# A change to a kernel

A Trainium2 kernel in raw Bass for eight cores. Each change is traced through the code before it is run; then its result is given, and at the end why.

## The inputs

From the reference program:

~~~python
kernel_name = 'mk_seq_preln_d1_jaxref_1024_4ea94b'
def setup_inputs(seed: int = 0):
    np.random.seed(seed)
    _w = jnp.asarray
    def _L0_attn_setup():
        import jax, jax.numpy as jnp
        import numpy as np
        B, T, D = (2, 2048, 1024)
        H = 16
        HD = D // H
        DL = 512
        NR = 64
        EPS = 1.1920929e-07
        def _rms_norm(x, w):
            ms = jnp.mean(jnp.square(x), axis=-1, keepdims=True)
            return x * jax.lax.rsqrt(ms + EPS) * w
        key = jax.random.key(seed)
        ks = jax.random.split(key, 10)
        s = 0.02
        return {'x': jax.random.normal(ks[0], (B, T, D), dtype=jnp.float32), 'W_DQ': jax.random.normal(ks[1], (DL, HD), dtype=jnp.float32) * s, 'W_UQ': jax.random.normal(ks[2], (HD, DL), dtype=jnp.float32) * s, 'W_DKV': jax.random.normal(ks[3], (2 * DL, HD), dtype=jnp.float32) * s, 'W_UKV': jax.random.normal(ks[4], (2 * HD, 2 * DL), dtype=jnp.float32) * s, 'W_QR': jax.random.normal(ks[5], (NR, HD), dtype=jnp.float32) * s, 'W_KR': jax.random.normal(ks[6], (NR, HD), dtype=jnp.float32) * s, 'W_O': jax.random.normal(ks[7], (HD, HD), dtype=jnp.float32) * s, 'q_norm_w': jnp.ones((HD,), dtype=jnp.float32), 'k_norm_w': jnp.ones((HD,), dtype=jnp.float32)}
    _L0_attn_in = _L0_attn_setup()
    def _L0_ffn_setup():
        import jax, jax.numpy as jnp
        import numpy as np
        N_EMBD = 1024
        N_STATE = 4096
        key = jax.random.key(seed)
        k_x, k_w1, k_b1, k_w2, k_b2 = jax.random.split(key, 5)
        x = jax.random.normal(k_x, (4, 2048, N_EMBD), dtype=jnp.float32)
        w1 = jax.random.normal(k_w1, (N_EMBD, N_STATE), dtype=jnp.float32) * (1.0 / np.sqrt(N_EMBD))
        b1 = jax.random.normal(k_b1, (N_STATE,), dtype=jnp.float32) * 0.02
        w2 = jax.random.normal(k_w2, (N_STATE, N_EMBD), dtype=jnp.float32) * (1.0 / np.sqrt(N_STATE))
        b2 = jax.random.normal(k_b2, (N_EMBD,), dtype=jnp.float32) * 0.02
        return {'x': x, 'w1': w1, 'b1': b1, 'w2': w2, 'b2': b2}
    _L0_ffn_in = _L0_ffn_setup()
    _d = {
        "L0_attn_x": _L0_attn_in["x"],
        "L0_attn_W_DQ": _L0_attn_in["W_DQ"],
        "L0_attn_W_UQ": _L0_attn_in["W_UQ"],
        "L0_attn_W_DKV": _L0_attn_in["W_DKV"],
        "L0_attn_W_UKV": _L0_attn_in["W_UKV"],
        "L0_attn_W_QR": _L0_attn_in["W_QR"],
        "L0_attn_W_KR": _L0_attn_in["W_KR"],
        "L0_attn_W_O": _L0_attn_in["W_O"],
        "L0_attn_q_norm_w": _L0_attn_in["q_norm_w"],
        "L0_attn_k_norm_w": _L0_attn_in["k_norm_w"],
        "L0_ffn_w1": _L0_ffn_in["w1"],
        "L0_ffn_b1": _L0_ffn_in["b1"],
        "L0_ffn_w2": _L0_ffn_in["w2"],
        "L0_ffn_b2": _L0_ffn_in["b2"],
    }
    _x0 = _d["L0_attn_x"]
    _d["L0_attn_x"] = jax.random.normal(jax.random.fold_in(jax.random.key(seed), 1), (32, 2048, 1024), dtype=_x0.dtype)
    del _x0
    return _d
~~~

## The kernel

This version passes the check below. Parts that the changes do not touch are left out, as marked.

~~~python
import numpy as np
import concourse.bass as bass
import concourse.mybir as mybir
from concourse.bass_utils import run_bass_kernel_spmd
from contextlib import ExitStack
F32 = mybir.dt.float32
BF16 = mybir.dt.bfloat16
AF = mybir.ActivationFunctionType
ALU = mybir.AluOpType
AX = mybir.AxisListType
B, T, D = 4, 2048, 1024
FF = 4096
H = 16
HD = 64
DL = 512
NFC = D // 128
NHC = FF // 128
NB = T // 512
NW = B * NB
NT = NW * 4
NPAIR = H // 2
NP = NW * NPAIR
NSLOT = NP * 4
LAG = 6
# ... lines 25 to 28 left out
NEG_BIG = -1e30
# ... lines 30 to 36 left out
def steps_in(gs):
    ns = qb_of(gs // 4) + 1 if 0 <= gs < NSLOT else 0
    m = (gs - LAG) // 4
    nk = qb_of(m) + 1 if 0 <= m < NP else 0
    return ns, nk, max(ns, nk, 1)
# ... lines 42 to 45 left out
def schedule():
    late = []
    first = 0
    q = 64
    evict = None
    stores = []
    credit = fill = 0.0
    for gs in range(-32, END):
        ns, nk, steps = steps_in(gs)
        m, part = divmod(gs - LAG, 4)
        w, s = divmod(gs, 32)
        combine = [("keys",) + e for e in keys_at(gs)]
        for i in range(steps):
            if i < ns:
                yield "score", gs, i
            if evict is not None:
                yield ("evict",) + evict
                stores.append([evict, 3])
                evict = None
            if i < nk:
# ... lines 66 to 77 stand in the diff
                    if q % 16 == 0:
                        evict = first - 1, q // 16 - 1
                    more = 0
                    if combine:
                        yield combine.pop(0)
                        more = 1
            for e in stores:
                e[1] -= 1
            while stores and stores[0][1] == 0:
                yield ("store",) + stores.pop(0)[0]
        for e in combine:
# ... lines 89 to 99 stand in the diff
                if q % 16 == 0:
                    evict = first - 1, q // 16 - 1
            for e, _ in stores:
                yield ("store",) + e
            stores = []
            for hc in range(NHC):
                if w > 0:
# ... lines 107 to 120 stand in the diff
            yield "evict", first - 1, q // 16
            yield "store", first - 1, q // 16
def context_slots():
    ends = {}
    done = []
    for kind, a, k in schedule():
        if kind == "context" and k == 4 * qb_of(a) + 3:
            done.append(a)
        if kind == "slot":
            ends[a] = done
            done = []
    return ends
CTX_IN = context_slots()
def tile_at(g, k):
    w, s = divmod(g, 32)
    tc, r = divmod(s - k, 4)
    if r == 0 and 0 <= tc < 4 and w + 1 < NW:
        yield (w + 1) * 4 + tc
def scaled_at(g, k):
    w, s = divmod(g, 32)
    if 0 <= s - BURST - 1 - k < 4 and 0 < w + 1 < NW:
        yield (w + 1) * 4 + s - BURST - 1 - k
# ... lines 143 to 149 stand in the diff
    x_in = nc.dram_tensor("x", [B, T, D], F32, kind="ExternalInput").ap()
    wdq_d = nc.dram_tensor("WDQ", [DL, HD], F32, kind="ExternalInput").ap()
# ... lines 152 to 154 left out
    wqr_d = nc.dram_tensor("WQR", [HD, HD], F32, kind="ExternalInput").ap()
    wkr_d = nc.dram_tensor("WKR", [HD, HD], F32, kind="ExternalInput").ap()
    wo_d = nc.dram_tensor("WO", [HD, HD], F32, kind="ExternalInput").ap()
    qw_d = nc.dram_tensor("QNW", [HD], F32, kind="ExternalInput").ap()
    kw_d = nc.dram_tensor("KNW", [HD], F32, kind="ExternalInput").ap()
    w1_d = nc.dram_tensor("W1", [D, FF], F32, kind="ExternalInput").ap()
    b1_d = nc.dram_tensor("B1", [FF], F32, kind="ExternalInput").ap()
    w2_d = nc.dram_tensor("W2", [FF, D], F32, kind="ExternalInput").ap()
    b2_d = nc.dram_tensor("B2", [D], F32, kind="ExternalInput").ap()
    y_out = nc.dram_tensor("y", [B, T, D], F32, kind="ExternalOutput").ap()
    x2s = nc.dram_tensor("x2s", [B * T, D], F32, kind="Internal").ap()
    k_s = nc.dram_tensor("k_s", [B, NPAIR, 128, T], BF16, kind="Internal").ap()
    v_s = nc.dram_tensor("v_s", [B, NPAIR, 128, 16, 128], BF16, kind="Internal").ap()
    w1_s = nc.dram_tensor("w1_s", [8, 128, NFC, 512], BF16, kind="Internal").ap()
    w2_s = nc.dram_tensor("w2_s", [8, 128, 16, 256], BF16, kind="Internal").ap()
    es = ExitStack()
    with es:
# ... lines 172 to 181 left out
        c_lneps = sb("c_lneps", [128, 1])
# ... lines 183 to 188 left out
        b2r = sb("b2r", [128, D], BF16)
        ps_s = ps("ps_s", [128, 1024])
        ps_t = ps("ps_t", [128, 1024])
        ps_f = ps("ps_f", [128, 1024])
        ps_pv = ps("ps_pv", [128, 512])
        ps_l = ps("ps_l", [128, 512])
        def sem(name):
            return nc.alloc_semaphore(name)
        def sems(name, k):
            return [nc.alloc_semaphore(f"{name}{i}") for i in range(k)]
        d_w = sem("d_w")
        d_b = sem("d_b")
        po_chain = sem("po_chain")
# ... lines 202 to 209 stand in the diff
        ac_rstd = sem("ac_rstd")
# ... lines 211 to 221 stand in the diff
        ac_rs = sem("ac_rs")
        po_xq = sem("po_xq")
        po_xk = sem("po_xk")
        d_xq = sems("d_xq", 2)
        d_xk = sems("d_xk", 4)
        d_vs = sems("d_vs", 2)
        ac_vt = sem("ac_vt")
        ac_k3 = sem("ac_k3")
        d_ks = sem("d_ks")
        d_kl = sems("d_kl", 4)
        d_vl = sems("d_vl", 2)
# ... lines 233 to 237 left out
        d_mr = sems("d_mr", 2)
        pe_t = sem("pe_t")
# ... lines 240 to 248 left out
        d_x2 = sems("d_x2", 3)
# ... lines 250 to 252 left out
        pe_h = sem("pe_h")
# ... lines 254 to 258 left out
        with ExitStack() as su:
# ... lines 260 to 278 left out
            b2_raw = tb("b2_raw", [128, D])
            b2_hi = tb("b2_hi", [128, D], BF16)
# ... lines 281 to 285 left out
        hT = sb("hT", [128, NHC * 512], BF16)
        with ExitStack() as att:
# ... lines 288 to 297 stand in the diff
            mv2 = [asb(f"mv2{i}", [128, 2], F32) for i in range(2)]
            lnv2 = [asb(f"lnv2{i}", [128, 1], F32) for i in range(2)]
            rstd2 = [asb(f"rstd2{i}", [128, 1], F32) for i in range(2)]
            x2T = asb("x2T", [128, NFC * 512])
            wst = [asb(f"wst{i}", [128, 4096]) for i in range(RING)]
            xr = [asb(f"xr{i}", [128, D], F32) for i in range(4)]
            k_sb = [asb(f"k_sb{i}", [128, T]) for i in range(4)]
# ... lines 305 to 309 left out
            xln = [asb(f"xln{i}", [128, D], F32) for i in range(2)]
# ... lines 311 to 313 left out
            kst = asb("kst", [128, 1024])
# ... lines 315 to 333 left out
        def sq_half(nt, r):
            if nt < 4:
# ... lines 336 to 346 stand in the diff
            g.memset(tri_q[:], 0.0).then_inc(po_chain, 1)
            g.memset(tri_k[:], 0.0).then_inc(po_chain, 1)
            g.memset(aux_w[:], 0.0).then_inc(po_chain, 1)
            g.wait_ge(po_chain, 4)
            g.affine_select(out=id_f[:], in_=id_f[:], compare_op=ALU.not_equal,
                            fill=1.0, base=0, pattern=[[-1, 128]],
                            channel_multiplier=1).then_inc(po_set, 1)
            g.affine_select(out=tri_q[:], in_=tri_q[:], compare_op=ALU.is_ge,
                            fill=NEG_BIG, base=0, pattern=[[-1, 128]],
                            channel_multiplier=1).then_inc(po_set, 1)
            g.affine_select(out=tri_k[:], in_=tri_k[:], compare_op=ALU.is_ge,
                            fill=NEG_BIG, base=0, pattern=[[1, 128]],
                            channel_multiplier=-1).then_inc(po_set, 1)
            g.wait_ge(po_set, 3)
            g.memset(aux_w[0:2, :], -1.0).then_inc(po_set, 1)
            g.memset(aux_w[HD:HD + 2, :], -1.0).then_inc(po_set, 1)
            g.wait_ge(po_set, 5)
            g.memset(ones_w[:], 1.0).then_inc(po_set, 1)
            g.memset(c_lneps[:], LN_EPS).then_inc(po_set, 1)
# ... lines 366 to 381 left out
            def load_x(n):
                w, tc = divmod(n, 4)
                b, qb = divmod(w, NB)
                t0 = qb * 512 + tc * 128
                dst, there, _ = x_tile(n)
                g.dma_start(out=dst[:], in_=x_in[b, t0:t0 + 128, :]).then_inc(there, 16)
            def load_xp(n):
                w, p = divmod(n, NPAIR)
                b, qb = divmod(w, NB)
                if n >= 3:
                    g.wait_ge(d_x2[n % 3], 16 * (n // 3))
# ... lines 393 to 396 left out
            def residual(n):
# ... lines 398 to 403 left out
                g.dma_start(out=x2s[w * 512:(w + 1) * 512, p * 128:(p + 1) * 128
                                    ].rearrange("(c k) f -> k c f", k=128),
                            in_=xp[n % 3][:].rearrange("p (c f) -> p c f", f=128)
                            ).then_inc(d_x2[n % 3], 16)
            def normalise(n):
                src, there, count = x_tile(n)
                g.wait_ge(there, count)
# ... lines 411 to 418 stand in the diff
                g.wait_ge(ac_rstd2, j + 1)
                if j >= 2:
# ... lines 421 to 427 stand in the diff
                if c >= RING:
                    g.wait_ge(d_sc[c % RING], 16 * (c // RING))
                    g.wait_ge(*consumed(c - RING))
                if c < 8:
                    src = w1_d[:, c * 512:(c + 1) * 512]
                    ne = 512
                else:
                    qr, half = divmod(c - 8, 2)
                    src = w2_d[half * 2048:(half + 1) * 2048, qr * 256:(qr + 1) * 256]
# ... lines 437 to 440 left out
            def scale(nt):
                wn, tc = divmod(nt, 4)
                g.wait_ge(ac_rs, scales_of(wn, tc))
                if nt >= 2:
                    g.wait_ge(d_xq[nt % 2], 16 * (nt // 2))
                g.wait_ge(d_xt[tc], 16 * (wn + 1))
                xh_h = xh[nt % 4][:].rearrange("p (h f) -> p h f", f=HD)
                rs_h = rs[:, tc * 32:(tc + 1) * 32].rearrange("p (h k) -> p h k", k=2)
                g.tensor_tensor(out=xq[nt % 2][:].rearrange("p (h f) -> p h f", f=HD),
                                in0=xh_h, in1=rs_h[:, :, 0:1].to_broadcast([128, H, HD]),
                                op=ALU.mult).then_inc(po_xq, 1)
                g.wait_ge(po_xq, nt + 1)
# ... lines 453 to 460 stand in the diff
                if kind == "first" and k % 4 == 1 and gs == 0:
                    cast_weights(k // 4 - 1 + RING)
# ... lines 463 to 472 left out
                for nt in tile_at(gs, 1):
                    normalise(nt)
                    if 2 <= nt and nt + 2 < NT:
                        g.wait_ge(po_xh, nt + 1)
# ... lines 477 to 483 left out
            for i in range(4):
                g.wait_ge(d_o[i], 16 * NW)
        def sync_program(sy):
            sy.dma_start(out=wdq_t[:].rearrange("p (c f) -> p c f", f=HD),
                         in_=wdq_d.rearrange("(c p) f -> p c f", p=128)).then_inc(d_w, 16)
            sy.dma_start(out=wuq_t[:], in_=wuq_d).then_inc(d_w, 16)
# ... lines 490 to 498 stand in the diff
                         ).then_inc(d_w, 16)
            sy.dma_start(out=b1_raw[:], in_=b1_d.rearrange("(c p) -> c p", p=128)
                         ).then_inc(d_b, 16)
            for r in range(4):
                sy.dma_start(out=b2_raw[32 * r:32 * r + 1, :],
                             in_=b2_d.rearrange("(o f) -> o f", o=1)).then_inc(d_b, 16)
            def tile_of(dst, tc):
                return dst[:].rearrange("p (c q) -> p c q", q=512)[:, :, tc * 128:(tc + 1) * 128]
            def x_transpose(n, dst):
                sy.wait_ge(po_xh, n + 1)
                sy.dma_start_transpose(out=dst, in_=xh[n % 4][:]).then_inc(d_xt[n % 4], 16)
            def store_weights(c):
                dst = w1_s[c] if c < 8 else w2_s[c - 8]
# ... lines 512 to 533 left out
            def scaled_transposes(nt):
                wn, tc = divmod(nt, 4)
                sy.wait_ge(po_xq, nt + 1)
                if wn >= 2:
                    sy.wait_ge(ac_ex, units_before(32 * (wn - 1)))
# ... lines 539 to 541 left out
                if wn > 0:
                    sy.wait_ge(ac_k3, 4 * wn)
# ... lines 544 to 552 left out
            def store(w, qr):
                b, qb = divmod(w, NB)
                sy.wait_ge(dv_y, 4 * w + qr + 1)
                sy.dma_start(out=y_out[b, qb * 512:(qb + 1) * 512, qr * 256:(qr + 1) * 256
# ... lines 557 to 562 stand in the diff
                if kind == "second" and k % 8 == 0 and gs == 0:
                    store_weights(8 + k // 8)
                if kind == "project" and k == 3:
                    store_values(gs)
                if kind == "scale":
                    scaled_transposes(gs)
                if kind == "first" and k % 4 == 1:
                    load_weights(16 * gs + k // 4 - 1 + RING)
                if kind == "second" and k % 8 == 2:
                    load_weights(16 * gs + 8 + k // 8 - 1 + RING)
                if kind == "store":
# ... lines 574 to 579 stand in the diff
                n, qt = divmod(gs, 4)
                if 1 <= n <= NP and qt == 0:
# ... lines 582 to 595 left out
                for nt in tile_at(gs, 3):
                    wn, tc = divmod(nt, 4)
                    if wn > 0:
# ... lines 599 to 622 stand in the diff
                    b, qb = divmod(wn, NB)
                    i = p // 2
# ... lines 625 to 631 stand in the diff
            wdq_c = wdq_t[:].rearrange("p (c f) -> p c f", f=HD)
            wdkv_c = wdkv_t[:].rearrange("p (c f) -> p c f", f=HD)
            t.wait_ge(d_w, 9 * 16)
            t.wait_ge(po_set, POSET)
# ... lines 636 to 639 left out
            t.transpose(su_a[0:HD, 320:384], wo_t[:], id_f[0:HD, 0:HD]).then_inc(pe_su, 1)
# ... lines 641 to 644 left out
            t.wait_ge(dv_su, 2)
# ... lines 646 to 666 left out
            t.wait_ge(d_b, 5 * 16)
            t.transpose(su_b[:, 640:640 + NHC], b1_raw[:], id_f[0:NHC, 0:NHC])
            t.wait_ge(dv_su, 4)
            t.matmul(su_b[0:HD, 512:576], wkr_t[:], t1_t[:], start=True, stop=True
                     ).then_inc(pe_su, 1)
            t.wait_ge(dv_su, 5)
            taken = None
            projected = None
            def ring_bank():
                if taken is not None:
                    t.wait_ge(*taken)
                return ps_t
            def score_unit(gs, ci):
                n, qt = divmod(gs, 4)
                w, p = divmod(n, NPAIR)
                qb = w % NB
# ... lines 683 to 689 stand in the diff
                if u >= 1:
                    t.wait_ge(dv_s, u)
                if projected is not None:
                    t.wait_ge(*projected)
                for hi in range(2):
# ... lines 695 to 739 left out
            def context(m, kb):
# ... lines 741 to 754 left out
                for hi in range(2):
                    i = t.matmul(ps_l[hi * HD:(hi + 1) * HD, q0:512], ones_w[:],
                                 p_t[tb_n % 4][:, hi * 512 + q0:(hi + 1) * 512],
                                 start=(kb == 0), stop=(kb == last))
                i.then_inc(pe_pv, 1)
            def project(nt, r):
                wn, tc = divmod(nt, 4)
                if r == 0:
# ... lines 763 to 780 stand in the diff
                for j in range(2):
                    c0 = (p0 + j) * 512
                    t.matmul(bank[:, j * 512:(j + 1) * 512], a_bd[:], xkT[:, c0:c0 + 512],
                             start=True, stop=False)
                    i = t.matmul(bank[:, j * 512:(j + 1) * 512], b_bd[:], xT[:, c0:c0 + 512],
                                 start=False, stop=True)
                i.then_inc(pe_t, 1)
            def first_layer(w, hc):
                k = w * NHC + hc
                c = 16 * w + hc // 4
                bank = (ps_f, ps_t)[hc % 4 // 2][:, hc % 2 * 512:(hc % 2 + 1) * 512]
                if hc == 0:
                    for i in range(2):
                        t.wait_ge(d_x2t[i], 16 * (2 * w + 2))
# ... lines 795 to 807 left out
                i.then_inc(pe_h, 1)
            def second_layer(w, q):
                qr, part = divmod(q, 16)
                c = 16 * w + 8 + q // 8
# ... lines 812 to 818 stand in the diff
                    if qr > 0:
                        t.wait_ge(dv_y, 4 * w + qr)
                    for j in range(2):
                        r0 = j * HD
                        t.matmul(ps_f[:, j * 512:(j + 1) * 512], bias_w[r0:r0 + HD, :],
# ... lines 824 to 835 left out
            for kind, a, k in schedule():
                if kind == "score":
                    score_unit(a, k)
                    projected = None
# ... lines 840 to 845 stand in the diff
                elif kind == "context":
                    context(a, k)
                elif kind == "first":
                    first_layer(a, k)
                    taken = ac_h, a * NHC + k + 1
                elif kind == "second":
                    second_layer(a, k)
                elif kind == "keys":
                    keys(a, k)
                    taken = ac_k3, 4 * a + k // 2 + 1
        def dve_program(v):
# ... lines 857 to 873 stand in the diff
            v.tensor_copy(wuqT[:], su_a[:, 0:256])
            v.tensor_copy(wqrT[:], su_a[0:HD, 256:320])
            v.tensor_copy(woT[:], su_a[0:HD, 320:384]).then_inc(dv_su, 1)
            v.wait_ge(pe_su, 2)
            v.tensor_copy(wukvT[:], su_b[:, :]).then_inc(dv_su, 1)
            v.wait_ge(pe_su, 3)
            v.wait_ge(d_w, 9 * 16)
# ... lines 881 to 889 left out
            i.then_inc(dv_su, 1)
            v.wait_ge(pe_su, 4)
            v.wait_ge(po_set, POSET)
# ... lines 893 to 901 left out
            i.then_inc(dv_su, 1)
            v.wait_ge(pe_su, 5)
            for r0 in (0, HD):
# ... lines 905 to 932 stand in the diff
                if m > 0:
# ... lines 934 to 946 left out
            def divide(m):
                v.wait_ge(ac_rl, m + 1)
                if m >= 2:
# ... lines 950 to 955 stand in the diff
                    n, qt = divmod(a, 4)
# ... lines 957 to 977 left out
                elif kind == "slot":
                    if summed is not None:
                        divide(summed)
                        summed = None
                    if 0 <= a < NSLOT and a % 4 == 3:
# ... lines 983 to 992 stand in the diff
                elif kind == "project" and k % 2 == 1:
                    v.wait_ge(ac_vt, 4 * a + k + 1)
# ... lines 995 to 997 left out
                    half = sq_half(a, k)
# ... lines 999 to 1004 stand in the diff
                    for j in range(2):
                        i = v.tensor_tensor(out=xr[k][:, j * 512:(j + 1) * 512],
                                            in0=ps_f[:, j * 512:(j + 1) * 512],
                                            in1=xr[k][:, j * 512:(j + 1) * 512], op=ALU.add)
                    i.then_inc(dv_y, 1)
        def act_program(a):
            def ln_rstd(n):
# ... lines 1012 to 1028 stand in the diff
                a.activation(out=rstd2[j % 2][:], in_=lnv2[j % 2][:], func=AF.Exp, scale=-0.5
                             ).then_inc(ac_rstd2, 1)
# ... lines 1031 to 1037 stand in the diff
                            in_=k_s[b, p, :, 0:512 * (qb + 1)]).then_inc(d_kl[n % 4], 16)
            def load_v(n):
                w, p = divmod(n, NPAIR)
# ... lines 1041 to 1049 left out
            def exp_block(m, kb, unit):
                q0 = max(0, kb - 4 * qb_of(m)) * 128
                tb_n = units_before(4 * m) + kb
                a.wait_ge(pe_t, unit + 1)
                if tb_n >= 4:
                    a.wait_ge(pe_pv, tb_n - 3)
                a.activation(
                    out=p_t[tb_n % 4][:].rearrange("p (h q) -> p h q", q=512)[:, :, q0:512],
                    in_=ps_t[:].rearrange("p (h q) -> p h q", q=512)[:, :, q0:512],
                    func=AF.Exp).then_inc(ac_ex, 1)
            def projected(nt, r):
                a.wait_ge(pe_pj, 4 * nt + r + 1)
                before = 2 * nt + r // 2 - (1 if nt < 4 else 0)
                if r % 2 == 0 and before > 0:
# ... lines 1064 to 1070 stand in the diff
                    in_=src[:, :, :, 0:128], func=AF.Square)
                a.activation(
                    out=vtok[nt % 2][:, r * 256:(r + 1) * 256].rearrange(
                        "p (j h e) -> p h j e", h=2, e=64),
                    in_=src[:, :, :, 128:192], func=AF.Copy).then_inc(ac_vt, 1)
            def rms(wn, t0, nt):
                c = slice(t0 * 32, (t0 + nt) * 32)
                n = scales_of(wn, t0 + nt - 1)
                a.wait_ge(dv_ms, 8 * wn + 2 * (t0 + nt))
                if wn > 0:
                    a.wait_ge(po_xk, 4 * wn)
                a.activation(out=lnr[:, c], in_=ms[:, c], func=AF.Ln, bias=c_rmseps[:],
                             scale=1.0 / HD).then_inc(ac_lnr, 1)
                a.wait_ge(ac_lnr, n)
                a.activation(out=rs[:, c], in_=lnr[:, c], func=AF.Exp, scale=-0.5
                             ).then_inc(ac_rs, 1)
# ... lines 1087 to 1095 stand in the diff
                if m > 0:
                    a.wait_ge(dv_cx, m)
# ... lines 1098 to 1103 stand in the diff
                    exp_block(b, k, ring)
                    ring += 1
                elif kind == "context" and k == 4 * qb_of(b) + 3:
                    inverse_sum(b)
# ... lines 1108 to 1125 stand in the diff
                elif kind == "project":
                    projected(b, k)
                elif kind == "scale":
                    rms(0, b, 1)
                elif kind == "first":
                    bank = (ps_f, ps_t)[k % 4 // 2]
                    c0 = k % 2 * 512
                    a.wait_ge(pe_h, b * NHC + k + 1)
                    if k == 0 and b > 0:
                        a.wait_ge(pe_y, 8 * b)
                    a.activation(out=hT[:, k * 512:(k + 1) * 512], in_=bank[:, c0:c0 + 512],
                                 func=AF.Gelu, bias=b1col[:, k:k + 1]).then_inc(ac_h, 1)
# ... lines 1138 to 1169 left out
~~~

## The check

Each version is built for the chip and then run in the instruction-level simulator with its race detector on. The run must end, and the outputs must be finite and agree with the reference within bounds. A version can fail by a data race, a semaphore race, a deadlock, NaN or inf, wrong values, a read of memory that it has not written, or a refusal by the build. The simulator fills memory that was never written with NaN and refuses most reads of bytes that still belong to an earlier tile.

## Change 1, to the kernel above

~~~diff
--- before.py
+++ after.py
@@ -66,12 +66,13 @@
                 yield "block", m, part * nk + i
                 late.append((m, part * nk + i))
             credit = min(credit + fill, 4)
+            last = 64 if first < NW - 1 else 32
             if len(late) > 2 or (late and nk == 0):
                 while len(late) > 1 or (late and nk == 0):
                     yield ("context",) + late.pop(0)
             else:
-                more = 1 if combine and q < 64 else 0
-                while evict is None and q < 64 and (credit >= 1 or more):
+                more = 1 if combine and q < last else 0
+                while evict is None and q < last and (credit >= 1 or more):
                     yield "second", first - 1, q
                     credit -= 1
                     q += 1
@@ -89,11 +90,18 @@
             yield e
         yield "slot", gs, 0
         if s == BURST:
+            if w == NW:
+                for e, _ in stores:
+                    yield ("store",) + e
+                stores = []
+                yield "tail", 0, 0
             while q < 64 or evict is not None:
                 if evict is not None:
                     yield ("evict",) + evict
                     stores.append([evict, 0])
                     evict = None
+                    if w == NW and q < 64:
+                        yield "tail", 1, 0
                     continue
                 yield "second", first - 1, q
                 q += 1
@@ -107,14 +115,16 @@
                     yield "first", first, hc
                 if hc % 2 == 1 and w + 1 < NW:
                     yield "project", (w + 1) * 4 + hc // 8, hc // 2 % 4
-                if hc % 8 == 7 and w < 0:
-                    yield "scale", hc // 8, 0
+                if hc % 8 == 1 and hc > 8 and w < 0:
+                    yield "scale", hc // 8 - 1, 0
+            if w < 0:
+                yield "scale", 3, 0
             if w > 0:
                 first += 1
                 q = 0
                 credit = 0.0
-                steps = sum(steps_in(g)[2] for g in range(gs + 1, gs + 33))
-                fill = (66 if first < NW - 1 else 44) / steps
+                steps = sum(steps_in(g)[2] for g in range(gs + 1, min(gs + 33, NSLOT + LAG)))
+                fill = (66 if first < NW - 1 else 34) / max(steps, 1)
     for q in range(64):
         yield "second", first - 1, q
         if q % 16 == 15:
@@ -143,7 +153,7 @@
 def ffn_tile_at(g, k):
     w, s = divmod(g, 32)
     tc, r = divmod(s - 9 - k, 2)
-    if r == 0 and 0 <= tc < 4 and w > 0:
+    if r == 0 and 0 <= tc < 4 and 0 < w < NW:
         yield w - 1, tc
 def build_program():
     nc = bass.Bass("TRN2", target_bir_lowering=False)
@@ -202,8 +212,10 @@
         po_set = sem("po_set")
         pe_su = sem("pe_su")
         dv_su = sem("dv_su")
+        ac_b2 = sem("ac_b2")
+        dv_k0 = sem("dv_k0")
         d_x = sems("d_x", 2)
-        d_x0 = sems("d_x0", 2)
+        d_x0 = sems("d_xfirst", 4)
         dv_bs = sem("dv_bs")
         dv_bn = sem("dv_bn")
         ac_lnv = sem("ac_lnv")
@@ -211,11 +223,12 @@
         po_xh = sem("po_xh")
         d_xt = sems("d_xt", 4)
         d_x2l = sems("d_x2l", 2)
+        d_xe = sems("d_xlast", 2)
         dv_bs2 = sem("dv_bs2")
         dv_bn2 = sem("dv_bn2")
         ac_lnv2 = sem("ac_lnv2")
         ac_rstd2 = sem("ac_rstd2")
-        po_x2h = sem("po_x2h")
+        x2_h = sem("x2_h")
         d_x2t = sems("d_x2t", 2)
         dv_ms = sem("dv_ms")
         ac_lnr = sem("ac_lnr")
@@ -288,10 +301,10 @@
             def asb(name, shape, dt=BF16):
                 return att.enter_context(nc.sbuf_tensor(name, shape, dt))
             xh = [asb(f"xh{i}", [128, D]) for i in range(4)]
-            bst = [asb(f"bst{i}", [128, 12], F32) for i in range(2)]
-            mv = [asb(f"mv{i}", [128, 2], F32) for i in range(2)]
-            lnv = [asb(f"lnv{i}", [128, 1], F32) for i in range(2)]
-            rstd = [asb(f"rstd{i}", [128, 1], F32) for i in range(2)]
+            bst = [asb(f"bst{i}", [128, 12], F32) for i in range(4)]
+            mv = [asb(f"mv{i}", [128, 2], F32) for i in range(4)]
+            lnv = [asb(f"lnv{i}", [128, 1], F32) for i in range(4)]
+            rstd = [asb(f"rstd{i}", [128, 1], F32) for i in range(4)]
             xl2 = [asb(f"xl2{i}", [128, D], F32) for i in range(2)]
             x2h = [asb(f"x2h{i}", [128, D]) for i in range(2)]
             bst2 = [asb(f"bst2{i}", [128, 12], F32) for i in range(2)]
@@ -336,11 +349,23 @@
                 return x2T[:, r // 2 * 1024:(r // 2 + 1) * 1024]
             return sq[:]
         def x_tile(n):
-            if n in (2, 3):
-                return xl2[n - 2], d_x0[n - 2], 16
-            return xln[n % 2], d_x[n % 2], 16 * (n // 2 + 1 - (1 if n > 3 else 0))
+            if n < 4:
+                return (xln[0], xln[1], xl2[0], xl2[1])[n], d_x0[n], 16
+            return xln[n % 2], d_x[n % 2], 16 * (n // 2 - 1)
         def scales_of(wn, tc):
             return tc + 1 if wn == 0 else wn + 4
+        def unit_bank(nt, r):
+            return (ps_s, ps_t, ps_f)[(4 * nt + r) % 3] if nt < 4 else ps_s
+        def keys_bank(wn, p0):
+            return ps_f if wn == 0 and p0 % 4 == 2 else ps_t
+        def keys_tile(wn, p0):
+            if wn == 0 and p0 > 0:
+                return x2T[:, (p0 // 2 + 1) % 4 * 1024:((p0 // 2 + 1) % 4 + 1) * 1024]
+            return kst[:]
+        def x2_tile(j):
+            if j >= NT - 2:
+                return xln[j % 2], d_xe[j % 2], 16
+            return xl2[j % 2], d_x2l[j % 2], 16 * (j // 2 + 1)
         POSET = 21
         def pool_program(g):
             g.memset(id_f[:], 0.0).then_inc(po_chain, 1)
@@ -411,8 +436,8 @@
                 g.wait_ge(ac_rstd, n + 1)
                 if n >= 4:
                     g.wait_ge(d_xk[n % 4], 16 * (n // 4))
-                g.tensor_scalar(out=xh[n % 4][:], in0=src[:], scalar1=mv[n % 2][:, 0:1],
-                                scalar2=rstd[n % 2][:], op0=ALU.subtract, op1=ALU.mult
+                g.tensor_scalar(out=xh[n % 4][:], in0=src[:], scalar1=mv[n % 4][:, 0:1],
+                                scalar2=rstd[n % 4][:], op0=ALU.subtract, op1=ALU.mult
                                 ).then_inc(po_xh, 1)
             def normalise2(j):
                 g.wait_ge(d_x2l[j % 2], 16 * (j // 2 + 1))
@@ -421,7 +446,7 @@
                     g.wait_ge(d_x2t[j % 2], 16 * (j // 2))
                 g.tensor_scalar(out=x2h[j % 2][:], in0=xl2[j % 2][:], scalar1=mv2[j % 2][:, 0:1],
                                 scalar2=rstd2[j % 2][:], op0=ALU.subtract, op1=ALU.mult
-                                ).then_inc(po_x2h, 1)
+                                ).then_inc(x2_h, 1)
             def cast_weights(c):
                 if c >= 16:
                     return
@@ -453,8 +478,6 @@
                 g.tensor_tensor(out=xh_h, in0=xh_h,
                                 in1=rs_h[:, :, 1:2].to_broadcast([128, H, HD]),
                                 op=ALU.mult).then_inc(po_xk, 1)
-            for n in range(4):
-                load_x(n)
             for kind, gs, k in schedule():
                 if kind == "scale":
                     scale(gs)
@@ -490,9 +513,6 @@
             sy.dma_start(out=wdkv_t[:].rearrange("p (c f) -> p c f", f=HD),
                          in_=wdkv_d.rearrange("(c p) f -> p c f", p=128)).then_inc(d_w, 16)
             sy.dma_start(out=wukv_t[:], in_=wukv_d).then_inc(d_w, 16)
-            sy.dma_start(out=wqr_t[:], in_=wqr_d).then_inc(d_w, 16)
-            sy.dma_start(out=wkr_t[:], in_=wkr_d).then_inc(d_w, 16)
-            sy.dma_start(out=wo_t[:], in_=wo_d).then_inc(d_w, 16)
             sy.dma_start(out=qw_col[:], in_=qw_d.rearrange("(f o) -> f o", o=1)
                          ).then_inc(d_w, 16)
             sy.dma_start(out=kw_col[:], in_=kw_d.rearrange("(f o) -> f o", o=1)
@@ -557,6 +577,30 @@
                                        ].rearrange("(c p) f -> p c f", p=128),
                              in_=xr[qr][:].rearrange("p (c f) -> p c f", f=256)
                              ).then_inc(d_o[qr], 16)
+            def load_rows(wf, tc):
+                j = wf * 4 + tc
+                if tc == 0:
+                    done = NPAIR * (wf + 1)
+                    for i in range(3):
+                        sy.wait_ge(d_x2[i], 16 * ((done - 1 - i) // 3 + 1))
+                if j >= NT - 2:
+                    sy.wait_ge(po_xh, NT)
+                elif j >= 2:
+                    sy.wait_ge(x2_h, j - 1)
+                else:
+                    sy.wait_ge(po_xh, 4)
+                dst, there, _ = x2_tile(j)
+                sy.dma_start(out=dst[:], in_=x2s[j * 128:(j + 1) * 128, :]).then_inc(there, 16)
+            def rows_transpose(wf, tc):
+                j = wf * 4 + tc
+                sy.wait_ge(x2_h, j + 1)
+                if tc == 0:
+                    if wf > 0:
+                        sy.wait_ge(pe_h, wf * NHC)
+                    else:
+                        sy.wait_ge(d_ks, 16 * 4)
+                sy.dma_start_transpose(out=tile_of(x2T, tc), in_=x2h[j % 2][:]
+                                       ).then_inc(d_x2t[j % 2], 16)
             for kind, gs, k in schedule():
                 if kind == "first" and k % 4 == 0 and gs == 0:
                     store_weights(k // 4)
@@ -574,6 +618,12 @@
                     store(gs, k)
                 if kind == "first" and k >= 28:
                     fetch(gs, k - 28)
+                if kind == "tail":
+                    for tc in range(4):
+                        if gs == 0:
+                            load_rows(NW - 1, tc)
+                        else:
+                            rows_transpose(NW - 1, tc)
                 if kind != "slot":
                     continue
                 w, s = divmod(gs, 32)
@@ -599,24 +649,9 @@
                         sy.wait_ge(ac_k3, 4 * wn)
                     x_transpose(nt, tile_of(xT, tc))
                 for wf, tc in ffn_tile_at(gs, 0):
-                    j = wf * 4 + tc
-                    if tc == 0:
-                        done = NPAIR * (wf + 1)
-                        for i in range(3):
-                            sy.wait_ge(d_x2[i], 16 * ((done - 1 - i) // 3 + 1))
-                    if j >= 2:
-                        sy.wait_ge(po_x2h, j - 1)
-                    else:
-                        sy.wait_ge(po_xh, 4)
-                    sy.dma_start(out=xl2[j % 2][:], in_=x2s[j * 128:(j + 1) * 128, :]
-                                 ).then_inc(d_x2l[j % 2], 16)
+                    load_rows(wf, tc)
                 for wf, tc in ffn_tile_at(gs, 5):
-                    j = wf * 4 + tc
-                    sy.wait_ge(po_x2h, j + 1)
-                    if wf > 0 and tc == 0:
-                        sy.wait_ge(pe_h, wf * NHC)
-                    sy.dma_start_transpose(out=tile_of(x2T, tc), in_=x2h[j % 2][:]
-                                           ).then_inc(d_x2t[j % 2], 16)
+                    rows_transpose(wf, tc)
                 for nt in scaled_at(gs, 1):
                     scaled_transposes(nt)
                 for wn, p in keys_at(gs):
@@ -625,7 +660,7 @@
                     sy.wait_ge(ac_k3, 4 * wn + i + 1)
                     sy.dma_start(out=k_s[b, p:p + 2, :, qb * 512:(qb + 1) * 512
                                          ].rearrange("r k t -> k r t"),
-                                 in_=kst[:].rearrange("p (r t) -> p r t", t=512)
+                                 in_=keys_tile(wn, p).rearrange("p (r t) -> p r t", t=512)
                                  ).then_inc(d_ks, 16)
         def pe_program(t):
             su_a, su_b = ps_t, ps_f
@@ -683,7 +718,10 @@
                 u = units_before(gs) + ci
                 wd = min(512, 128 * (4 * qb + qt + 1) - ci * 512)
                 if qt == 0 and ci == 0:
-                    t.wait_ge(d_kl[n % 4], 16 * (n // 4 + 1))
+                    if n >= 4:
+                        t.wait_ge(d_kl[n % 4], 16 * (n // 4))
+                    else:
+                        t.wait_ge(dv_k0, n + 1)
                     if p == 0:
                         for i in range(2):
                             t.wait_ge(d_xq[i], 16 * (2 * w + 2))
@@ -763,18 +801,27 @@
                     t.wait_ge(d_xt[tc], 16 * (wn + 1))
                     if tc == 0 and wn > 0:
                         t.wait_ge(dv_s, units_before(32 * (wn - 1) + BURST + 1))
-                if 4 * nt + r > 0:
+                if wn > 0:
                     t.wait_ge(ac_vt, 4 * nt + r)
+                elif 4 * nt + r >= 3:
+                    t.wait_ge(ac_vt, 4 * nt + r - 2)
                 for j in range(2):
                     c0 = (2 * r + j) * 512 + tc * 128
                     for hi in range(2):
                         r0 = hi * HD
-                        i = t.matmul(ps_s[:, hi * 512 + j * 192:hi * 512 + (j + 1) * 192],
+                        i = t.matmul(unit_bank(nt, r)[:, hi * 512 + j * 192:
+                                                      hi * 512 + (j + 1) * 192],
                                      xT[r0:r0 + HD, c0:c0 + 128],
                                      wqkv[r0:r0 + HD, :], start=True, stop=True)
                 i.then_inc(pe_pj, 1)
             def keys(wn, p0):
-                bank = ring_bank()
+                if wn == 0:
+                    bank = keys_bank(wn, p0)
+                    t.wait_ge(ac_vt, 16)
+                    if p0 >= 4:
+                        t.wait_ge(ac_k3, p0 // 2 - 1)
+                else:
+                    bank = ring_bank()
                 if p0 == 0:
                     for i in range(4):
                         t.wait_ge(d_xk[i], 16 * (wn + 1))
@@ -812,7 +859,7 @@
                 if q == 0:
                     t.wait_ge(ac_h, (w + 1) * NHC)
                     if w == 0:
-                        t.wait_ge(dv_su, 7)
+                        t.wait_ge(dv_su, 6)
                 if q % 8 == 0:
                     t.wait_ge(*arrived(c))
                 if part == 0:
@@ -840,6 +887,8 @@
                 elif kind == "project":
                     project(a, k)
                     projected = ac_vt, 4 * a + k + 1
+                    if a < 4:
+                        taken = projected
                 elif kind == "block":
                     key_block(a, k)
                     taken = ac_ex, units_before(4 * a) + k + 1
@@ -857,17 +906,17 @@
             def ln_stats(n):
                 src, there, count = x_tile(n)
                 v.wait_ge(there, count)
-                if n >= 2:
-                    v.wait_ge(dv_bn, n - 1)
+                if n >= 4:
+                    v.wait_ge(dv_bn, n - 3)
                 for half in range(2):
-                    i = v.bn_stats(out=bst[n % 2][:, half * 6:half * 6 + 6],
+                    i = v.bn_stats(out=bst[n % 4][:, half * 6:half * 6 + 6],
                                    in_=src[:, half * 512:(half + 1) * 512])
                 i.then_inc(dv_bs, 1)
                 v.wait_ge(dv_bs, n + 1)
-                if n >= 2:
-                    v.wait_ge(po_xh, n - 1)
-                v.bn_aggr(out=mv[n % 2][:], in_=bst[n % 2][:]).then_inc(dv_bn, 1)
-            for n in range(2):
+                if n >= 4:
+                    v.wait_ge(po_xh, n - 3)
+                v.bn_aggr(out=mv[n % 4][:], in_=bst[n % 4][:]).then_inc(dv_bn, 1)
+            for n in range(4):
                 ln_stats(n)
             su_a, su_b = ps_t, ps_f
             v.wait_ge(pe_su, 1)
@@ -905,28 +954,32 @@
                 i = v.tensor_scalar(out=b_bd[r0:r0 + HD, r0:r0 + HD], in0=su_b[0:HD, 512:576],
                                     scalar1=0.125, scalar2=None, op0=ALU.mult)
             v.tensor_copy(b1col[:], su_b[:, 640:640 + NHC]).then_inc(dv_su, 1)
-            def split_bias():
-                for r0 in (32, 96):
-                    i = v.tensor_copy(b2_hi[r0:r0 + 1, :], b2_raw[r0:r0 + 1, :])
-                i.then_inc(dv_su, 1)
-                v.wait_ge(dv_su, 6)
+            def bias_rest():
+                v.wait_ge(ac_b2, 1)
                 for r0 in (0, HD):
-                    v.tensor_copy(b2r[r0:r0 + 1, :], b2_raw[r0:r0 + 1, :])
                     i = v.tensor_tensor(out=b2r[r0 + 32:r0 + 33, :], in0=b2_raw[r0 + 32:r0 + 33, :],
                                         in1=b2_hi[r0 + 32:r0 + 33, :], op=ALU.subtract)
                 i.then_inc(dv_su, 1)
             def ln_stats2(j):
-                v.wait_ge(d_x2l[j % 2], 16 * (j // 2 + 1))
+                src, there, count = x2_tile(j)
+                v.wait_ge(there, count)
                 if j >= 2:
                     v.wait_ge(dv_bn2, j - 1)
                 for half in range(2):
                     i = v.bn_stats(out=bst2[j % 2][:, half * 6:half * 6 + 6],
-                                   in_=xl2[j % 2][:, half * 512:(half + 1) * 512])
+                                   in_=src[:, half * 512:(half + 1) * 512])
                 i.then_inc(dv_bs2, 1)
                 v.wait_ge(dv_bs2, j + 1)
                 if j >= 2:
-                    v.wait_ge(po_x2h, j - 1)
+                    v.wait_ge(x2_h, j - 1)
                 v.bn_aggr(out=mv2[j % 2][:], in_=bst2[j % 2][:]).then_inc(dv_bn2, 1)
+            def last_normalise(j):
+                src, there, count = x2_tile(j)
+                v.wait_ge(ac_rstd2, j + 1)
+                v.wait_ge(d_x2t[j % 2], 16 * (j // 2))
+                v.tensor_scalar(out=x2h[j % 2][:], in0=src[:], scalar1=mv2[j % 2][:, 0:1],
+                                scalar2=rstd2[j % 2][:], op0=ALU.subtract, op1=ALU.mult
+                                ).then_inc(x2_h, 1)
             def row_max(m):
                 nu = qb_of(m) + 1
                 v.wait_ge(dv_s, units_before(4 * m + 4))
@@ -950,6 +1003,11 @@
                     v.wait_ge(d_cx[m % 2], 16 * (m // 2))
                 v.tensor_tensor(out=cx[m % 2][:], in0=ps_pv[:, :], in1=rl[:], op=ALU.mult
                                 ).then_inc(dv_cx, 1)
+            def first_keys(p0):
+                v.wait_ge(ac_k3, p0 // 2 + 1)
+                for j in range(2):
+                    v.tensor_copy(k_sb[p0 + j][:, 0:512],
+                                  keys_tile(0, p0)[:, j * 512:(j + 1) * 512]).then_inc(dv_k0, 1)
             summed = None
             for kind, a, k in schedule():
                 if kind == "score":
@@ -983,10 +1041,8 @@
                         row_max(a // 4)
                     if a == NSLOT:
                         split_max(NP - 1)
-                    if a == -4:
-                        split_bias()
                     for nt in tile_at(a, 0):
-                        if nt >= 2:
+                        if nt >= 4:
                             ln_stats(nt)
                     for wf, tc in ffn_tile_at(a, 2):
                         ln_stats2(wf * 4 + tc)
@@ -999,6 +1055,22 @@
                     v.tensor_reduce(out=ms[:, c0:c0 + 16],
                                     in_=half.rearrange("p (h f) -> p h f", f=HD),
                                     axis=AX.X, op=ALU.add).then_inc(dv_ms, 1)
+                    if a == 3 and k == 3:
+                        bias_rest()
+                elif kind == "keys" and a == 0 and k < 4:
+                    first_keys(k)
+                elif kind == "tail":
+                    j = NT - 4
+                    if a == 0:
+                        ln_stats2(j)
+                        ln_stats2(j + 1)
+                        last_normalise(j)
+                        ln_stats2(j + 2)
+                    else:
+                        last_normalise(j + 1)
+                        ln_stats2(j + 3)
+                        last_normalise(j + 2)
+                        last_normalise(j + 3)
                 elif kind == "evict":
                     v.wait_ge(pe_y, 8 * a + 2 * k + 2)
                     v.wait_ge(d_xr[k], 16 * (a + 1))
@@ -1012,17 +1084,17 @@
                 a.wait_ge(dv_bn, n + 1)
                 if n == 0:
                     a.wait_ge(po_set, POSET)
-                if n >= 2:
-                    a.wait_ge(po_xh, n - 1)
-                a.activation(out=lnv[n % 2][:], in_=mv[n % 2][:, 1:2], func=AF.Ln, bias=c_lneps[:]
+                if n >= 4:
+                    a.wait_ge(po_xh, n - 3)
+                a.activation(out=lnv[n % 4][:], in_=mv[n % 4][:, 1:2], func=AF.Ln, bias=c_lneps[:]
                              ).then_inc(ac_lnv, 1)
                 a.wait_ge(ac_lnv, n + 1)
-                a.activation(out=rstd[n % 2][:], in_=lnv[n % 2][:], func=AF.Exp, scale=-0.5
+                a.activation(out=rstd[n % 4][:], in_=lnv[n % 4][:], func=AF.Exp, scale=-0.5
                              ).then_inc(ac_rstd, 1)
             def ln_rstd2(j):
                 a.wait_ge(dv_bn2, j + 1)
                 if j >= 2:
-                    a.wait_ge(po_x2h, j - 1)
+                    a.wait_ge(x2_h, j - 1)
                 a.activation(out=lnv2[j % 2][:], in_=mv2[j % 2][:, 1:2], func=AF.Ln,
                              bias=c_lneps[:]).then_inc(ac_lnv2, 1)
                 a.wait_ge(ac_lnv2, j + 1)
@@ -1031,7 +1103,7 @@
             def load_k(n):
                 w, p = divmod(n, NPAIR)
                 b, qb = divmod(w, NB)
-                a.wait_ge(d_ks, 16 * (4 * w + p // 2 + 1))
+                a.wait_ge(d_ks, 16 * (4 * w + p // 2 + 1 if w > 0 else 4))
                 if n >= 4:
                     a.wait_ge(ac_ex, units_before(4 * (n - 3)))
                 a.dma_start(out=k_sb[n % 4][:, 0:512 * (qb + 1)],
@@ -1064,7 +1136,7 @@
                     a.wait_ge(dv_ms, before)
                 if r == 0 and nt >= 2:
                     a.wait_ge(d_vs[nt % 2], 16 * (nt // 2))
-                src = ps_s[:].rearrange("p (h c) -> p h c", c=512)[:, :, 0:384
+                src = unit_bank(nt, r)[:].rearrange("p (h c) -> p h c", c=512)[:, :, 0:384
                                                   ].rearrange("p h (j e) -> p h j e", e=192)
                 a.activation(
                     out=sq_half(nt, r)[:, r % 2 * 512:(r % 2 + 1) * 512].rearrange("p (j h e) -> p h j e", h=2, e=128),
@@ -1087,9 +1159,9 @@
             def combined(wn, p0, unit):
                 i = 4 * wn + p0 // 2
                 a.wait_ge(pe_t, unit + 1)
-                if i >= 1:
+                if wn > 0:
                     a.wait_ge(d_ks, 16 * i)
-                a.activation(out=kst[:], in_=ps_t[:], func=AF.Copy
+                a.activation(out=keys_tile(wn, p0), in_=keys_bank(wn, p0)[:], func=AF.Copy
                              ).then_inc(ac_k3, 1)
             def inverse_sum(m):
                 a.wait_ge(pe_pv, units_before(4 * m + 4))
@@ -1098,6 +1170,24 @@
                 a.activation(out=rl[:], in_=ps_l[:, :], func=AF.Ln).then_inc(ac_ll, 1)
                 a.wait_ge(ac_ll, m + 1)
                 a.activation(out=rl[:], in_=rl[:], func=AF.Exp, scale=-1.0).then_inc(ac_rl, 1)
+            for n in (0, 1):
+                dst, there, _ = x_tile(n)
+                a.dma_start(out=dst[:], in_=x_in[0, n * 128:(n + 1) * 128, :]).then_inc(there, 16)
+            a.dma_start(out=wqr_t[:], in_=wqr_d).then_inc(d_w, 16)
+            a.dma_start(out=wkr_t[:], in_=wkr_d).then_inc(d_w, 16)
+            a.dma_start(out=wo_t[:], in_=wo_d).then_inc(d_w, 16)
+            for n in (2, 3):
+                dst, there, _ = x_tile(n)
+                a.dma_start(out=dst[:], in_=x_in[0, n * 128:(n + 1) * 128, :]).then_inc(there, 16)
+            for n in range(4):
+                ln_rstd(n)
+            a.wait_ge(d_b, 5 * 16)
+            a.wait_ge(po_set, POSET)
+            for r0 in (0, HD):
+                a.activation(out=b2_hi[r0 + 32:r0 + 33, :], in_=b2_raw[r0 + 32:r0 + 33, :],
+                             func=AF.Copy)
+                i = a.activation(out=b2r[r0:r0 + 1, :], in_=b2_raw[r0:r0 + 1, :], func=AF.Copy)
+            i.then_inc(ac_b2, 1)
             ring = 0
             for kind, b, k in schedule():
                 if kind == "block":
@@ -1108,18 +1198,22 @@
                     if b + 2 < NP:
                         load_v(b + 2)
                 elif kind == "slot":
-                    for n in range(NP):
+                    for n in range(4, NP):
                         if b == 4 * n - (3 if n % NPAIR == 0 else 6):
                             load_k(n)
                     if b in (0, 1):
                         load_v(b)
                     for nt in tile_at(b, 1):
-                        ln_rstd(nt)
+                        if nt >= 4:
+                            ln_rstd(nt)
                     for wf, tc in ffn_tile_at(b, 3):
                         ln_rstd2(wf * 4 + tc)
                     for nt in scaled_at(b, 0):
                         if nt % 4 == 0:
                             rms(nt // 4, 0, 4)
+                elif kind == "tail":
+                    for j in range(NT - 4, NT - 1) if b == 0 else (NT - 1,):
+                        ln_rstd2(j)
                 elif kind == "keys":
                     combined(b, k, ring)
                     ring += 1
~~~

### Trace

1. Hunks in order.
- `schedule`: `last` limits `q`; "tail" events; "scale" moves; `fill` changes.
- `ffn_tile_at`: stops at `w < NW`.
- Semaphores: `ac_b2`, `dv_k0`, four `d_x0` ("d_xfirst"), `d_xe`, and `x2_h` for `po_x2h`.
- `bst`, `mv`, `lnv`, `rstd`: four each.
- Helpers: `x_tile`, `unit_bank`, `keys_bank`, `keys_tile`, `x2_tile`.
- Pool: index mod 4; the first `load_x` calls leave.
- Sync: three weight loads leave; `load_rows`, `rows_transpose`, tail; key store source.
- PE: `d_kl` and `dv_k0` waits; three project banks; keys banks; `dv_su` 6.
- DVE: four early stats, `bias_rest`, `last_normalise`, `first_keys`, tail.
- ACT: early loads, early `ln_rstd`, bias copies, `load_k` from n=4, `combined`, tail.

2. Schedule count. After the burst of w=15, `first`=15 and `last`=32. Could "tail", 1 be yielded twice? It is yielded for each pending evict with `q < 64` in the w=16 burst, so `q` must already be 32 with its evict gone. `fill` is 34/steps over slots up to 517, and each later slot adds one more step, after slot 518 with nothing in `late`. Blocks alternate between draining `late` and spending credit, so the cap of 4 does not bind for long. The last FFN load slots reach s = 9+5+6 = 20 in the passing layout, so the burst is well past slot 518 and `q` sits at 32. The evict follows one step later. In the burst q=48 gives one tail 1, and q=64 gives none. The value of `BURST` is left out, but the burst follows those slots.

3. Does the schedule then repeat `second`? After the w=16 burst `first`=16 and `q`=0, and the closing loop emits 64. Any remaining slot would also have repeated work in the old code with its limit of 64, so END closes at the burst. `steps` is then 0 and `max(steps, 1)` protects the division.

4. Tail, first part. Sync loads j=60 (`x2_h`≥59) and 61 (≥60) into `xl2`, then 62 and 63 into `xln` after `po_xh`≥64, which covers the last normalise reads. DVE runs stats 60 and 61, normalise 60 (`ac_rstd2`≥61, `d_x2t[0]`≥480, thirty transposes), then stats 62, whose `x2_h`≥61 is its own increment. ACT `ln_rstd2(62)` waits for the same value. No cycle appears.

5. Tail, second part. Transpose 60 waits `x2_h`≥61 and `pe_h`≥480. DVE normalises 61 (`d_x2t[1]`≥480), does stats 63, then normalises 62 with `ac_rstd2`≥63 from tail 0 and `d_x2t[0]`≥496 from transpose 60. For 63, ACT tail 1 gives `ac_rstd2`=64 after `dv_bn2`=64, and transpose 61 gives 496. `first_layer(15)` waits 512 on each, which is 32 transposes. All counts meet.

6. Is `x2_h`, raised by Pool and DVE, a semaphore race? Pool makes 1..60. Sync waited for 60 in `rows_transpose(14, 3)` before issuing load 60, and DVE's 61 needs that load. The increments are ordered, so no wait can be met by the wrong one.

7. First tiles. `x_tile(n<4)` gives four distinct tiles and semaphores. n=4 uses `d_x[0]` at 16·(2-1)=16, its first increment now; n=5 likewise; n=6 uses 32. `load_x(4)` still follows `po_xh`≥3. With four `mv` buffers, `po_xh`≥n-3 names normalise(n-4), the last reader. `d_w` gets six on sync and three on ACT, 144 in total, matching `9 * 16`.

8. Bias. ACT writes `b2_hi` rows 32 and 96 and `b2r` rows 0 and 64 after `d_b`≥80 and `po_set`≥21. DVE waits `ac_b2` and writes `b2r` rows 32 and 96. `dv_su` goes 5 to 6, and `second_layer` waits 6. Start partitions are quadrant starts, and both inputs of the subtraction share one. `hT` may reuse the setup space, yet `bias_rest` sits before all slots of w=0 in DVE order, far ahead of the first Gelu.

9. Projection banks. Unit u uses bank u%3; unit 3 waits `ac_vt`≥1, unit 15 waits ≥13, naming u-3. The increment sits on the second ACT read of the bank. Setup's use of `ps_t` and `ps_f` ends with `dv_su`≥5. Unit 16 returns to `ps_s` and waits for 16.

10. Moved scales. Scale 0 at hc=9 waits `dv_ms`≥2 after project(0,3); scale 2 at hc=25 waits 6; scale 3 at the end waits 8. DVE needs nothing from ACT beyond `ac_vt` already given.

11. First keys. All wait `ac_vt`≥16. p0=0 uses `ps_t`, 2 `ps_f`, 4 `ps_t` with `ac_k3`≥1, 6 `ps_f` with ≥2. Tiles are `kst` and slices 2, 3, 0 of `x2T`. Slice 0 held squares, but ACT passed `dv_ms`≥8 in scale 3. Does keys p0=4 meet a block in `ps_t`? Blocks begin at slot 6; the lines of `keys_at` are left out. The old load of pair 0 at slot -3 and pair 2 at slot 2 puts the early keys before that, but the last two are not fixed by printed lines. Afterwards `taken` is `ac_k3` 4, which guards the first block and, through it, `ps_f` in `first_layer`.

12. Key loading. `first_keys` writes pairs 0..3 with `dv_k0` 1..4; `score_unit` waits n+1. Pair 4 is loaded at slot 10 after `d_ks`≥64 and the `ac_ex` count of pair 0, and score waits `d_kl[0]`≥16, its first increment. Four key stores in flight share `d_ks`, but only the full 64 is awaited. For wn=1, `combined` waits 64 then 80, so later partial counts are serialised.

13. `x2T` reuse. `rows_transpose(0,0)` waits `d_ks`≥64, covering the stores. DVE's read of slice 2 precedes `dv_bn2` in its order, which leads by `ac_rstd2` and `x2_h` to that transpose. `kst` is rewritten in wave 1 after ACT has waited on `dv_ms` of wave 1, later than the DVE read.

14. Weighing. No printed line gives a failure. The riskiest new access is the overwrite of `x2T` by the tail and first-wave transposes beside key tiles, closed by `sy.wait_ge(d_ks, 16 * 4)` and `sy.wait_ge(pe_h, wf * NHC)`. The residual risk is the unseen `keys_at` against the dropped `ring_bank()` wait and the slot 10 load. The forecast is that the version passes.

Verdict before the run: it passes the check (chance of passing: 77 in 100).

### Result

The version passed the check. It also gave the right result on a Trainium2 chip.

## Why change 1 passed

A near version failed with a data race:

~~~text
PsumBankConflict: PSUM bank conflict (core 0): DVE READ(ps_t) and the earlier Activation READ(ps_t) both use PSUM bank 2, partitions 0-31, and nothing orders them: the earlier instruction is Activation instruction #60 and engine DVE is only synchronized with Activation instructions through #59.
Prior Instruction I-42053 : ACT Activation out=[dt.bfloat16@kst_set:[[1024, 128], [1, 1024]]] in=[dt.float32@ps_t_set:[[1024, 128], [1, 1024]], 0, 1, 0] func=ActivationFunctionType.Copy  update:S[ac_k3]++1
Current Instruction I-36467 : DVE TensorCopy out=[dt.bfloat16@k_sb0_set:[[2048, 128], [1, 512]]] in=[dt.float32@ps_t_set:[[1024, 128], [1, 512]]]  update:S[dv_k0]++1
~~~

From that version to this one:

~~~diff
--- before.py
+++ after.py
@@ -821,5 +821,4 @@
                     if p0 >= 4:
                         t.wait_ge(ac_k3, p0 // 2 - 1)
-                        t.wait_ge(dv_k0, p0 - 2)
                 else:
                     bank = ring_bank()
@@ -1006,8 +1005,8 @@
                                 ).then_inc(dv_cx, 1)
             def first_keys(p0):
-                v.wait_ge(pe_t, p0 // 2 + 1)
+                v.wait_ge(ac_k3, p0 // 2 + 1)
                 for j in range(2):
                     v.tensor_copy(k_sb[p0 + j][:, 0:512],
-                                  keys_bank(0, p0)[:, j * 512:(j + 1) * 512]).then_inc(dv_k0, 1)
+                                  keys_tile(0, p0)[:, j * 512:(j + 1) * 512]).then_inc(dv_k0, 1)
             summed = None
             for kind, a, k in schedule():
~~~

The new place where the near version broke is the early key copy, where the ACT copy in `combined` and the DVE copy in `first_keys` both want the product of `keys(0, p0)`. In the near version `first_keys` waited `v.wait_ge(pe_t, p0 // 2 + 1)` and read `keys_bank(0, p0)`. ACT also waits only on `pe_t`, so both could read `ps_t` together. The message names that pair: DVE I-36467 writing `k_sb0` and ACT I-42053 writing `kst`, both in PSUM bank 2, with DVE synchronised only through ACT instruction #59.

The rule is in the PSUM skill page and in the message: two engines on one bank and quadrant collide, reads against reads included.

This version has `v.wait_ge(ac_k3, p0 // 2 + 1)` and reads `keys_tile(0, p0)`, which is SBUF. DVE thus leaves the bank alone and starts after ACT has finished writing the tile. The dropped PE wait `t.wait_ge(dv_k0, p0 - 2)` guarded a DVE bank read that no longer exists. For `ps_t` reuse at p0=4, `t.wait_ge(ac_k3, p0 // 2 - 1)` gives 1, the completed ACT read.

The trace in hindsight. The forecast was right. One label in step 2 is false: s = 9+5+6 = 20 is the last slot of the FFN transposes (`ffn_tile_at(gs, 5)`), while the loads (`ffn_tile_at(gs, 0)`) end at s = 15; the bound on the burst that the step draws from 20 is unaffected. Steps 11 to 13 came nearest: they count the banks, tiles and semaphores of the early keys, but never ask whether DVE and ACT share a bank, and never quote `v.wait_ge(ac_k3, p0 // 2 + 1)`. Step 14 names the `x2T` overwrite as the riskiest access, which is not where the near version broke. Steps 2 and 3 rest on the unprinted `BURST` and `END`, step 8 on a guessed layout of setup memory, and step 11 on the unprinted `keys_at`. The result settles these for this schedule: no repeated tail, no overlap seen, and `load_k(4)` at slot 10 with `d_ks` 64 does not deadlock.

To carry over. When a second engine is given a copy of a PSUM product that another engine also evacuates, check that the two reads are ordered or that the second reads the SBUF copy after the first engine's completion semaphore; a shared wait on the matmul does not order them.
